# A change to a kernel

A Trainium2 kernel in raw Bass. Each change is traced through the code before it is run; then its result is given, and at the end why.

## The inputs

From the reference program:

~~~python
kernel_name = 'mk_cond_resid_d4_seqx_r4_9d0153'
~~~

The reference program's inputs, by name, type and shape:

~~~text
x: float32 [32, 64, 1024]
itok_B_78_3631: int32 [32]
itok_B_0_15: int32 [32]
itok_B_1_14: int32 [32]
itok_B_2_6: int32 [32]
L0_cond_log_dt: float32 [64]
L0_cond_C: float32 [64, 64, 2]
L0_cond_log_A_real: float32 [64, 64]
L0_cond_A_imag: float32 [64, 64]
L0_cond_D: float32 [64]
L1_cond_weight: float32 [16, 1024, 1024]
L2_cond_weight: float32 [16, 1024, 1024]
L3_cond_W_gate: float32 [2752, 1024]
L3_cond_W_up: float32 [2752, 1024]
L3_cond_W_down: float32 [1024, 2752]
L3_cond_A_gate: float32 [1, 16, 16, 1024]
L3_cond_B_gate: float32 [1, 16, 2752, 16]
L3_cond_A_up: float32 [1, 16, 16, 1024]
L3_cond_B_up: float32 [1, 16, 2752, 16]
L3_cond_A_down: float32 [1, 16, 16, 2752]
L3_cond_B_down: float32 [1, 16, 1024, 16]
~~~

## The kernel

This version passes the check below. Parts that the changes do not touch are left out, as marked.

~~~python
import math
from contextlib import ExitStack
import concourse.bass as bass
from concourse import mybir
F32 = mybir.dt.float32
F32R = mybir.dt.float32r
I32 = mybir.dt.int32
ALU = mybir.AluOpType
ACT = mybir.ActivationFunctionType
P = 128
B, H, L = 32, 64, 1024
LT = L // P
# ... lines 13 to 16 left out
CH = 8
NCHUNK = H // CH
AHEAD = 2
TG = 2
RING = 4
PAIRS = CH // TG
assert PAIRS == RING == 4
WC = 4
WK = LT // 2
WN = L // 2
NPICK = 16
STEPS = (B + NPICK) // 2
SPARE = 3
assert STEPS <= B
FF = 2752
FT = -(-FF // P)
HALF = FF % P
TILE = 512
NTILE = ROWS // TILE
TB = TILE // H
R = 16
NST = 2
SEQ = B // NST
GR = 4
GS = SEQ // GR
GC = GS * H
# ... lines 43 to 49 stand in the diff
A11, S2, A12, S1, S3, A22, S4 = range(7)
B11, T2, B21, T1, T3, T4, B22 = range(7)
K0, K1 = S3, S4
HI = [6, 0, 8, 1, 12, 10, 4]
LO = [7, 3, 9, 2, 13, 11, 5]
# ... lines 55 to 85 left out
def build(nc, ins, out):
    with ExitStack() as ctx:
        sem = lambda name: ctx.enter_context(nc.semaphore(name))
        def sb(stack, name, shape, dt=F32):
            return stack.enter_context(nc.sbuf_tensor(name, shape, dt))
# ... lines 91 to 93 left out
        lora_a = nc.dram_tensor("picked_a", [NST, GR, P, 2, GS, LT * R], F32).ap()
        lora_ad = nc.dram_tensor("picked_ad", [NST, P, SEQ, FT, R], F32).ap()
        lora_b = nc.dram_tensor("picked_b", [NST, FT, HALF, GR, 2, P], F32).ap()
        lora_bd = nc.dram_tensor("picked_bd", [NST, 2, 2, HALF, LT, P], F32).ap()
        Xs = ExitStack()
        X = sb(Xs, "X", [P, B + SPARE, LT, H])
        region = nc.sbuf_base
        REGION = 100 * 1024
        with ExitStack() as s:
# ... lines 103 to 135 left out
            found = sb(s, "found", [2, 5, STEPS])
# ... lines 137 to 143 left out
        with ExitStack() as s:
            parts = [sb(s, f"part{k}", [P, WK, WN], F32R) for k in range(4)]
# ... lines 146 to 152 stand in the diff
            sb(s, "gap", [P, (region + REGION - nc.sbuf_base) // 4])
            W = sb(s, "W", [P, WC, WK, WN])
        with ExitStack() as s:
            sb(s, "below_early", [P, (14 * KH + 12) * TILE])
# ... lines 157 to 162 stand in the diff
            s = ExitStack()
            if offset:
                sb(s, f"below_{above}", [P, offset // 4])
            return s
        with placed(0) as s:
            ahl = sb(s, "ahl", [P, 2, 2, TILE], F32R)
            lt = sb(s, "lt", [P, GR, 2, P], F32R)
            adraw = sb(s, "adraw", [P, SEQ, R])
# ... lines 171 to 174 left out
        with placed(OPS_AT) as s:
# ... lines 176 to 180 left out
            rows = [sb(s, f"rows{k}", [P, KH, TILE], F32R) for k in range(14)]
            raw = sb(s, "raw", [P, 4, TILE])
# ... lines 183 to 194 left out
        with placed(ROWS_AT, "rraw") as s:
            rraw = [sb(s, f"rraw{k}", [P, KH, TILE]) for k in range(14)]
# ... lines 197 to 221 left out
        u_in = [sem(f"u_in{i}") for i in range(RING)]
        toep_in = [sem(f"toep_in{i}") for i in range(RING)]
# ... lines 224 to 232 left out
        conv_done = sem("conv_done")
        conv_free = sem("conv_free")
        x1_done = sem("x1_done")
        w_in = [sem(f"w_in{i}") for i in range(WC)]
        table_ready = sem("table_ready")
        ident_set = sem("ident_set")
# ... lines 239 to 241 left out
        chunk_done = sem("chunk_done")
        rows_hi = sem("rows_hi")
        rows_cut = sem("rows_cut")
        prod_copied = sem("prod_copied")
        turned = sem("turned")
        half_turned = sem("half_turned")
        half_added = sem("half_added")
        step_added = sem("step_added")
        lora_out = sem("lora_out")
        rows_done = sem("rows_done")
        x_saved = [sem(f"x_saved{k}") for k in range(NST)]
        cleared = sem("cleared")
        group_in = [sem(f"group_in{g}") for g in range(GR)]
        araw_in = sem("araw_in")
# ... lines 256 to 261 left out
        t_raw = sem("t_raw")
# ... lines 263 to 273 left out
        ad_lo = sem("ad_lo")
        sums = sem("sums")
        op_hi = sem("op_hi")
        op_lo = sem("op_lo")
# ... lines 278 to 303 left out
        def _(sp):
            sp.dma_start(par[:], ins["params"]).then_inc(par_in, 16)
            sp.dma_start(drow[:], ins["D"]).then_inc(drow_in, 16)
            sp.dma_start(leni[:], ins["length"].to_broadcast([P, B])).then_inc(length_in, 16)
# ... lines 308 to 311 left out
            def load_inputs(g, i):
                chans = bass.ds(g * TG, TG)
                sp.dma_start(urev[:, i], ins["urev"][:, chans]).then_inc(u_in[i], 16)
                sp.dma_start(u[:, i], ins["u"][:, chans]).then_inc(u_in[i], 16)
            def load_toeplitz(g, i):
                base = kpad[bass.ds(g * TG, TG), 1:1 + L]
                src = bass.AP(tensor=base.tensor, offset=base.offset, ap=[[1, P], [KPAD, TG], [1, L]])
# ... lines 319 to 330 stand in the diff
            sp.wait_ge(k_out, 16)
            for q in range(RING):
                load_toeplitz(q, q)
            with sp.Fori(0, NCHUNK - 1) as c:
                for k in range(PAIRS):
                    reload(c, RING + k)
            for k in range(RING, PAIRS):
                reload(NCHUNK - 1, k)
            sp.wait_ge(table_ready, 1)
            before = 0
            for layer, w in enumerate((ins["w1"], ins["w2"])):
                count = sp.value_load(counts[layer:layer + 1, 0:1], min_val=B // 2, max_val=STEPS)
                with sp.Fori(0, count) as it:
                    pick = sp.value_load(table[layer:layer + 1, 0, bass.ds(it, 1)],
                                         min_val=0, max_val=NPICK - 1)
                    for c in range(WC):
                        sp.wait_ge(w_lo, (it + before) * WC + (c + 1))
                        sp.dma_start(W[:, c], w[bass.ds(pick, 1), c].rearrange("a p i o -> (a p) i o")
                                     ).then_inc(w_in[c], 16)
                before = before + count
            def load_projection(st, g):
# ... lines 352 to 354 left out
                else:
                    sp.dma_start(lraw[:].rearrange("p g c w -> p (g c w)"),
                                 lora_a[st, g].rearrange("p c s w -> p (c s w)")).then_inc(lraw_in, 16)
# ... lines 358 to 362 left out
            def load_down_ranks(st, u):
                sp.dma_start(adraw[:], lora_ad[st, :, :, bass.ds(u, 1)].rearrange("p s a r -> p s (a r)")
                             ).then_inc(adraw_in, 16)
            def load_quarter(k, u, ahead=0):
                sp.dma_start(raw[:, k], ins["wgu"][bass.ds(u * 4 + ((ahead - 1) * 4 + k), 1)]
                             .rearrange("a p w -> (a p) w")).then_inc(raw_in[k], 16)
            def first_loads():
                def group(g):
                    sp.dma_start(graw[:, g], lora_a[0, g].rearrange("p c s (l r) -> p (c s) l r", r=R)
                                 ).then_inc(group_in[g], 16)
                sp.wait_ge(lora_out, GATHERED)
                group(0)
                group(1)
                sp.wait_ge(w_lo, before * WC + 3)
                load_last()
                group(2)
# ... lines 379 to 383 left out
                for k in range(2):
                    part = slice(k * SEQ, (k + 1) * SEQ)
# ... lines 386 to 389 left out
            def load_last():
                for half in range(2):
                    sp.dma_start(raw[:, 2 + half], ins["wlast"][half]).then_inc(raw_in[2 + half], 16)
# ... lines 393 to 396 left out
            def load_rest(st):
# ... lines 398 to 407 left out
                load_down_ranks(st, 0)
            def store_acts(st, u):
                rows = HALF if isinstance(u, int) and u == 0 else P
                for j, (act_, ready) in enumerate(((s0, V_ACT0), (s1, V_ACT1))):
                    sp.wait_ge(evict, emptied(st, u, ready))
                    sp.dma_start(acts[st, j, bass.ds(u, 1), 0:rows].rearrange("a p w -> (a p) w"),
                                 act_[0:rows]).then_inc(act_out, 16)
            def next_ranks(st, u):
                sp.wait_ge(lt_lo, u + (st * FT + 1))
                load_ranks(st, u + 1)
            def next_quarters(st, u):
                sp.wait_ge(sums, u * 4 + (st * 4 * (FT - 1) + (3 if isinstance(u, int) and u == 0 else 2)))
                load_quarter(2, u, 2)
                sp.wait_ge(sums, u * 4 + (st * 4 * (FT - 1) + 3))
                for k, slot in ((0, A11), (1, A12), (3, A22)):
                    sp.wait_ge(op_lo, cut_count(st, u + 1, slot))
                    load_quarter(k, u, 2)
            def unit(st, u):
                store_acts(st, u - 1)
                next_ranks(st, u)
                sp.wait_ge(ad_lo, u + st * FT)
                load_down_ranks(st, u)
            def load_down(at, tile):
# ... lines 431 to 435 left out
                if f is not None:
                    sp.dma_start(wraw[:, m % 2], ins["wd"][f]).then_inc(wd_in[m % 2], 32)
                else:
                    sp.dma_start(wraw[0:HALF, m % 2], ins["wdh"]).then_inc(wd_in[m % 2], 16)
# ... lines 440 to 463 left out
            def load_rows(st, n):
                l, part = n // 9, n % 9
                place, j, half = ((HI[T2], 1, 0), (HI[T1], 0, 0), (LO[B11], 0, 0), (LO[B21], 0, 1), (LO[B22], 1, 1),
                                  (LO[T2], 1, 1), (LO[T4], 0, 1), (LO[T3], 1, 1), (HI[T3], 1, 0))[part]
                b0 = st * SEQ + j * TB
                sp.dma_start(rraw[place][:, l].rearrange("p (b h) -> p b h", h=H),
                             xs[:, b0:b0 + TB, half * KH + l]).then_inc(bop_in, 16)
            first_loads()
            for st in range(NST):
# ... lines 473 to 482 stand in the diff
                next_ranks(st, FT - 2)
                for at in range(2):
                    load_down(at, 2 * st)
                sp.wait_ge(ad_lo, (st + 1) * FT - 2)
                load_down_ranks(st, FT - 2)
                store_acts(st, FT - 2)
                sp.wait_ge(ad_lo, (st + 1) * FT - 1)
                load_down_ranks(st, FT - 1)
# ... lines 491 to 505 left out
                for at in range(NPAN):
                    load_down(at, 2 * st + 1)
                    load_acts(at, 2 * st + 1)
# ... lines 509 to 515 stand in the diff
            for k in range(LT // 2):
                mine = slice(2 * k, 2 * k + 2)
# ... lines 518 to 521 left out
        def _(pool):
# ... lines 523 to 538 left out
            pool.iota(steps[:], pattern=[[1, STEPS]], base=0, channel_multiplier=0,
                      allow_small_or_imprecise_dtypes=True).then_inc(consts, 1)
            for k in range(2):
                pool.iota(spare[:, k].rearrange("l (t u) -> l t u", u=2), pattern=[[0, STEPS // 2], [k, 2]],
# ... lines 543 to 546 left out
            pool.affine_select(out=tri[:], in_=tri[:], compare_op=ALU.is_ge, fill=0.0, base=-1,
                               pattern=[[1, B], [-1, B]], channel_multiplier=0).then_inc(consts, 1)
# ... lines 549 to 568 stand in the diff
            def store(tile):
                for k in range(2):
# ... lines 571 to 586 stand in the diff
            pool.wait_ge(mask_set, 1)
            pool.affine_select(out=wide, in_=wide, compare_op=ALU.is_ge, fill=0.0, base=0,
                               pattern=[[-R, TB], [0, H]], channel_multiplier=1).then_inc(mask_set, 1)
            pool.wait_ge(mask_set, 2)
            pool.affine_select(out=wide, in_=wide, compare_op=ALU.is_ge, fill=0.0, base=R - 1,
                               pattern=[[R, TB], [0, H]], channel_multiplier=-1).then_inc(mask_set, 1)
            pool.wait_ge(mask_set, 3)
            pool.tensor_copy(mask[HALF:P, 0:GC], mask[HALF:P, GC:TILE]).then_inc(mask_set, 1)
            pool.wait_ge(t3_raw, 1)
            pool.wait_ge(x_saved[0], 16)
# ... lines 597 to 602 stand in the diff
            store(1)
# ... lines 604 to 610 stand in the diff
            act.wait_ge(half_arg, 1)
            nc.scalar.activation(ex[:, 8:10], ex[:, 8:10], ACT.Sin).then_inc(half_sin, 1)
# ... lines 613 to 632 left out
            def cut_chunk(g, c):
                act.wait_ge(w_in[c], (g + 1) * 16)
                act.wait_ge(chunk_done, g * WC + (c + 1))
                nc.scalar.activation(wh[c][:], W[:, c], ACT.Copy).then_inc(w_hi, 1)
            def copy_product(g, o):
                act.wait_ge(chunk_done, g * WC + (o + 3 + WC))
                act.wait_ge(turned, g + 1)
                nc.scalar.activation(prod[:, o * WN:(o + 1) * WN], bank(o), ACT.Copy).then_inc(prod_copied, 1)
            def places(s):
                return [act.value_load(table[layer:layer + 1, 1 + k, bass.ds(s, 1)],
                                       min_val=0, max_val=B + SPARE - 1) for k in range(2)]
            def step_rows_hi(seqs, g, half):
                act.wait_ge(chunk_done, g * WC + (2 * half + 2))
# ... lines 646 to 650 left out
            def picked_step(it, g):
                cut_chunk(g, 0)
                seqs = places(it)
                act.wait_ge(step_added, g + 1)
# ... lines 655 to 657 left out
                cut_chunk(g, 2)
                copy_product(g - 1, 1)
                step_rows_hi(seqs, g, 1)
                cut_chunk(g, 3)
            act.wait_ge(table_ready, 1)
            act.wait_ge(k_out, NCHUNK * 16)
            base = 0
            for layer in range(2):
                count = act.value_load(counts[layer:layer + 1, 0:1], min_val=B // 2, max_val=STEPS)
# ... lines 667 to 675 stand in the diff
                    copy_product(base - 1, 0)
                    act.wait_ge(half_added, 1)
                    step_rows_hi(seqs, base, 0)
                    copy_product(base - 1, 1)
                    cut_chunk(base, 2)
                    act.wait_ge(step_added, base + 2)
                step_rows_hi(seqs, base, 1)
                if layer == 0:
                    cut_chunk(base, 2)
# ... lines 685 to 691 left out
            def by_rows(op):
                return op.rearrange("p l (b h) -> p b l h", h=H)
            def rows_in(st, j, half):
                b0 = st * SEQ + j * TB
                return X[:, b0:b0 + TB, half * KH:(half + 1) * KH]
            def operand_hi(i, src):
                copy(rows[HI[i]][:], src).then_inc(bop_hi, 1)
            def rows_hi_of(i, j, half):
                copy(by_rows(rows[HI[i]][:]), rows_in(0, j, half)).then_inc(bop_hi, 1)
# ... lines 701 to 705 left out
            def group_hi_of(g):
                act.wait_ge(group_in[g], 16)
                copy(group_hi[g].rearrange("p l (b r) -> p b l r", r=R), graw[:, g]).then_inc(ap_hi, 2)
            def raw_ready(count):
                act.wait_ge(t_raw, count)
# ... lines 711 to 809 left out
            def unit(st, u):
                if not isinstance(u, int):
                    copy_p1(st, u)
                    down_ranks_hi(st, u - 1, at_step(st, u - 1, AD))
                hi(st, u + 1, A11)
                if isinstance(u, int):
                    gate_t0(st, u)
                hi(st, u + 1, S2)
                if not isinstance(u, int):
                    gate_t0(st, u)
                hi(st, u + 1, A12)
                hi(st, u + 1, S1)
                hi(st, u + 1, S3)
                hi(st, u + 1, A22)
                act_t0(st, u)
                hi(st, u + 1, S4)
                gate_t1(st, u)
                ranks_hi(st, u + 1)
                act_t1(st, u)
# ... lines 829 to 867 left out
            act.wait_ge(w_lo, last_step * WC + (WC + 1))
            group_hi_of(1)
            copy_product(last_step, 0)
            act.wait_ge(w_lo, last_step * WC + (WC + 3))
# ... lines 872 to 878 left out
            rows_hi_of(B22, 1, 1)
            act.wait_ge(ap_done, 4)
# ... lines 881 to 890 stand in the diff
                    act.wait_ge(cleared, 2 * st + 2)
                    ranks_projected(st, 0)
# ... lines 893 to 944 left out
        def _(dve):
            V = nc.vector
            linked = [0]
            def link(ins, before=0):
                linked[0] += 1
                ins.then_inc(dve_link, 1)
                dve.wait_ge(dve_link, before + linked[0])
# ... lines 952 to 1028 left out
            def add_conv(c, i):
                q = c * PAIRS + i
                dve.wait_ge(conv_done, q + 1)
                mi = masked[:, i % 2].rearrange("p e l b -> p e (l b)")
                V.tensor_tensor(out=mi, in0=bank(i % RING).rearrange("p (e w) -> p e w", e=2),
                                in1=lmask[:].rearrange("p l b -> p (l b)").unsqueeze(1)
                                .to_broadcast([P, 2, LT * B]), op=ALU.mult).then_inc(conv_free, 1)
                dve.wait_ge(conv_free, q + (RING + 1))
                V.tensor_tensor(out=X[:, 0:B].rearrange("p b l h -> p h l b")[:, bass.ds(c * CH + 2 * i, 2)],
                                in0=masked[:, i % 2], in1=u[:, i % RING],
                                op=ALU.add).then_inc(x1_done, 1)
# ... lines 1040 to 1042 left out
            one = exi[:, 0].bitcast(F32)
# ... lines 1044 to 1105 left out
            def find_members():
# ... lines 1107 to 1109 left out
                link(V.reduce_sum(found[:, 2], pair[:, 0:STEPS], axis=mybir.AxisListType.X))
            def place_members():
                for k in range(2):
                    tt(hit[k][:], hit[k][:], over_b(seqs[:], STEPS), ALU.mult)
# ... lines 1114 to 1117 left out
                V.tensor_copy(table[:], found[:, 2:5]).then_inc(table_ready, 1)
# ... lines 1119 to 1127 stand in the diff
                quarter_turns(c + AHEAD, before)
                add_conv(c, 2)
# ... lines 1130 to 1138 stand in the diff
                                op=ALU.subtract).then_inc(w_lo, 1)
# ... lines 1140 to 1159 stand in the diff
                lts = slice(half * WK, (half + 1) * WK)
                for k, seq in enumerate(both):
                    dve.wait_ge(rows_hi, g * 4 + (2 * half + k + 1))
                    mine = slice(k * H, (k + 1) * H)
                    V.tensor_tensor(out=rl[:, lts, mine],
                                    in0=X[:, bass.ds(seq, 1), lts].rearrange("p a l h -> p (a l) h"),
                                    in1=rh[:, lts, mine].bitcast(F32), op=ALU.subtract).then_inc(rows_cut, 1)
            def turned_rows(seq, k, at, n):
                rows = X[:, bass.ds(seq, 1), at * WK:(at + n) * WK].rearrange("p a l h -> p (a l) h")
                return V.tensor_tensor(out=rows, in0=ps[:, TURN + at:TURN + at + n].rearrange(
                    "p c (l w) -> p (c l) w", w=2 * H)[:, :, k * H:(k + 1) * H], in1=rows, op=ALU.add)
            def add_step(s, g):
                for k, seq in enumerate(places(s, layer)):
                    dve.wait_ge(turned, g + 2)
                    ins_ = turned_rows(seq, k, 0, 2)
                ins_.then_inc(step_added, 1)
            def add_last_half(both, at, g):
                if at == 0:
                    dve.wait_ge(half_turned, layer + 1)
                else:
                    dve.wait_ge(turned, g + 2)
                for k, seq in enumerate(both):
                    ins_ = turned_rows(seq, k, at, 1)
                ins_.then_inc(half_added if at == 0 else step_added, 1)
            def picked_step(it, g):
                cut_chunk(g, 0)
                both = places(it, layer)
                step_rows_lo(both, g, 0)
                cut_chunk(g, 1)
                cut_chunk(g, 2)
                step_rows_lo(both, g, 1)
                add_step(it - 1, g - 1)
                cut_chunk(g, 3)
# ... lines 1193 to 1201 stand in the diff
                    step_rows_lo(both, base, 1)
                    cut_chunk(base, 2)
                    cut_chunk(base, 3)
                with dve.Fori(1, count) as it:
                    picked_step(it, base + it)
                last = places(count - 1, layer)
                base = base + count
                if layer == 0:
                    cut_chunk(base, 0)
                    cut_chunk(base, 1)
                if layer == 0:
                    add_last_half(last, 0, base - 1)
                    both = places(0, 1)
# ... lines 1215 to 1219 left out
            def sub(to, a, b):
                return V.tensor_tensor(out=to, in0=a, in1=b, op=ALU.subtract)
# ... lines 1222 to 1225 left out
            def by_rows(op):
                return op.rearrange("p l (b h) -> p b l h", h=H)
            def rows_in(j, half):
                b0 = j * TB
                return X[:, b0:b0 + TB, half * KH:(half + 1) * KH]
            def rows_lo_of(i, j, half, count):
                dve.wait_ge(bop_hi, count)
                sub(by_rows(rows[LO[i]][:]), rows_in(j, half), by_rows(rows[HI[i]][:]).bitcast(F32)).then_inc(bop_lo, 1)
            def block_lo_of(i, j, half, k, count):
                dve.wait_ge(bop_hi, count)
                b0 = j * TB
                one = lambda place: rows[place][:, k].rearrange("p (b h) -> p b h", h=H)
                sub(one(LO[i]), X[:, b0:b0 + TB, half * KH + k], one(HI[i]).bitcast(F32)).then_inc(bop_lo, 1)
            def operand_lo(i, src, count):
                dve.wait_ge(bop_hi, count)
                sub(rows[LO[i]][:], src, rows[HI[i]][:].bitcast(F32)).then_inc(bop_lo, 1)
            def group_lo_of(g):
                dve.wait_ge(ap_hi, 2 * g + 2)
                hi_, lo_ = (a.rearrange("p l (b r) -> p b l r", r=R) for a in (group_hi[g], group_lo[g]))
                sub(lo_, graw[:, g], hi_.bitcast(F32)).then_inc(ap_lo, 2)
            def projection_lo(st, g, half):
# ... lines 1247 to 1250 left out
                sub(lo_[:, :, mine], src[:, :, mine], hi_[:, :, mine].bitcast(F32)).then_inc(ap_lo, 1)
            def half_unit_lo(st):
# ... lines 1253 to 1255 left out
                sub(to[1], raw[:, 2], to[0].bitcast(F32)).then_inc(op_lo, 3)
                dve.wait_ge(op_hi, cut_count(st, 0, 6))
                sub(to[3], raw[:, 3], to[2].bitcast(F32)).then_inc(op_lo, 4)
# ... lines 1259 to 1263 left out
            def ranks_cut(st, j):
                dve.wait_ge(tm_hi, st * 2 + j + 1)
                for c in range(2):
                    own = slice(c * HALF, (c + 1) * HALF)
                    pair = lambda a: a[:, c, 2 * j:2 * j + 2].rearrange("p g w -> p (g w)")
                    last = sub(pair(tml[0:HALF]), sraw[own, 2 + j], pair(tmh[own]).bitcast(F32))
                last.then_inc(tm_lo, 1)
# ... lines 1271 to 1278 left out
            def add_weights(st, u):
# ... lines 1280 to 1285 left out
                dve.wait_ge(sums, done + 1)
                sub(sraw[:, 1], sraw[:, 0], raw[:, 0]).then_inc(sums, 1)
                dve.wait_ge(raw_in[1], u * 16 + st * (FT - 1) * 16)
                dve.wait_ge(sums, done + 3)
                sub(sraw[:, 3], raw[:, 1], sraw[:, 1]).then_inc(sums, 1)
            def lo(st, u, i):
                dve.wait_ge(op_hi, cut_count(st, u, i))
                src = raw[:, (A11, A12, -1, A22).index(i)] if i in (A11, A12, A22) else \
                    sraw[:, (S1, S2, S3, S4).index(i)]
                sub(opl[:, i], src, oph[:, i].bitcast(F32)).then_inc(op_lo, 1)
# ... lines 1296 to 1324 left out
            def v_lo0(st, u):
                dve.wait_ge(act_hi, u * 2 + (st * 2 * FT + 1))
                sub(ahl[:, 0, 1], s0, ahl[:, 0, 0].bitcast(F32)).then_inc(evict, 1)
# ... lines 1328 to 1336 left out
            def v_lo1(st, u):
                dve.wait_ge(act_hi, u * 2 + (st * 2 * FT + 2))
                sub(ahl[:, 1, 1], s1, ahl[:, 1, 0].bitcast(F32)).then_inc(evict, 1)
            def first_sums(st, k):
                done = st * 4 * (FT - 1)
                if k == 0:
                    dve.wait_ge(raw_in[2], 16 + (st * FT + 1) * 16)
                    dve.wait_ge(raw_in[3], 16 + (st * FT + 1) * 16)
                    add(sraw[:, 0], raw[:, 2], raw[:, 3]).then_inc(sums, 1)
                if k == 1:
                    dve.wait_ge(raw_in[0], 16 + st * (FT - 1) * 16)
                    dve.wait_ge(sums, done + 1)
                    sub(sraw[:, 1], sraw[:, 0], raw[:, 0]).then_inc(sums, 1)
                if k == 2:
                    dve.wait_ge(tm_lo, (st + 1) * 2)
                    sub(sraw[:, 2], raw[:, 0], raw[:, 2]).then_inc(sums, 1)
                    dve.wait_ge(raw_in[1], 16 + st * (FT - 1) * 16)
                    dve.wait_ge(sums, done + 2)
# ... lines 1355 to 1365 stand in the diff
                dve.wait_ge(evict, emptied(st, 0, V_U2))
                mul(s0[top], bank(BANK_F)[low], s0[top]).then_inc(evict, 7)
# ... lines 1368 to 1372 left out
                down_ranks_lo(st, 0)
                dve.wait_ge(act_hi, st * 2 * FT + 2)
# ... lines 1375 to 1380 stand in the diff
                lo(st, 1, A22)
                if st == 0:
                    operand_lo(T4, rraw[LO[T4]][:], 13)
                v_u2(st, 1)
                v_g0(st, 1)
                lo(st, 1, S4)
                v_silu0(st, 1)
                v_u4(st, 1)
                v_u3(st, 1)
                v_up1(st, 1)
# ... lines 1391 to 1398 stand in the diff
                lo(st, 2, 3)
                v_g1(st, 1)
                lo(st, 2, 4)
                v_silu1(st, 1)
                lo(st, 2, 5)
                v_act1(st, 1)
                lo(st, 2, 6)
                v_lo1(st, 1)
            def unit(st, u):
                ranks_lo(st, u)
                down_ranks_lo(st, u - 1)
                add_weights(st, u + 1)
                lo(st, u + 1, 0)
                v_u2(st, u)
                v_g0(st, u)
                lo(st, u + 1, 1)
                v_silu0(st, u)
                lo(st, u + 1, 2)
                v_u4(st, u)
                lo(st, u + 1, 3)
                v_u3(st, u)
                v_up1(st, u)
                lo(st, u + 1, 4)
                v_up0(st, u)
                v_act0(st, u)
                v_rank1(st, u)
                lo(st, u + 1, 5)
                v_lo0(st, u)
                v_g1(st, u)
                lo(st, u + 1, 6)
                v_silu1(st, u)
                v_act1(st, u)
                v_lo1(st, u)
            def weights_lo(at, tile):
                m = tile * NPAN + at
                dve.wait_ge(wd_hi, m + 1)
                sub(wdl[:, m % 2], wraw[:, m % 2], wdh[:, m % 2].bitcast(F32)).then_inc(wd_lo, 1)
            def acts_lo(at, tile):
# ... lines 1437 to 1440 left out
                sub(acb_l[:, q % 2], raw[:, q % 2], acb_h[:, q % 2].bitcast(F32)).then_inc(ac_lo, 1)
# ... lines 1442 to 1476 left out
            def add_tile(o, tile):
# ... lines 1478 to 1483 left out
                rows = resid[tile % 2][:, :, o]
                add(rows, bank(o).rearrange("p (b h) -> p b h", h=H), rows).then_inc(d_added, 1)
            dve.wait_ge(w_lo, base * WC + WC)
# ... lines 1487 to 1491 left out
            dve.wait_ge(step_added, base + 2)
            V.memset(tick[:, 6:7], 0.0).then_inc(rows_done, 1)
# ... lines 1494 to 1499 left out
            sub(by_rows(rraw[HI[T2]][:]), rows_in(1, 0), rows_in(0, 0)).then_inc(t_raw, 1)
# ... lines 1501 to 1526 stand in the diff
                last_unit(st)
                down_ranks(st)
# ... lines 1529 to 1533 left out
                for n in range(2, NPAN):
# ... lines 1535 to 1537 left out
                    if n == 2:
                        dve.wait_ge(bop_in, 36 * 16)
                        sub(rraw[HI[T2]][:], rraw[HI[T2]][:], rraw[HI[T1]][:]).then_inc(t_raw, 1)
# ... lines 1541 to 1548 left out
                    if n == 7:
                        dve.wait_ge(t_raw, 3)
                        sub(rraw[LO[T2]][:], rraw[LO[T2]][:], rraw[HI[T2]][:]).then_inc(t_raw, 1)
                    if n == 8:
                        dve.wait_ge(t_raw, 4)
                        sub(rraw[LO[T4]][:], rraw[LO[T4]][:], rraw[LO[T2]][:]).then_inc(t_raw, 1)
                    if n == 9:
                        dve.wait_ge(t_raw, 5)
                        operand_lo(T2, rraw[LO[T2]][:], 18)
                    if n == 10:
                        sub(rraw[LO[T3]][:], rraw[LO[T3]][:], rraw[HI[T3]][:]).then_inc(t_raw, 1)
# ... lines 1560 to 1575 left out
        def _(pe):
# ... lines 1577 to 1585 left out
            def convolve(c, i):
                pe.wait_ge(u_in[i % RING], (c * (PAIRS // RING) + (i // RING + 1)) * 32)
                pe.wait_ge(toep_in[i % RING], (c * (PAIRS // RING) + (i // RING + 1)) * 16)
                pe.wait_ge(conv_free, c * PAIRS + (i + 1))
                for e in range(TG):
                    rows = urev[:, i % RING, e].rearrange("p l b -> p (l b)")
# ... lines 1592 to 1610 left out
            def chunk(g, c, blocks=range(WK)):
                half, o = c // 2, c % 2
                if blocks[0] == 0:
                    pe.wait_ge(w_lo, g * WC + (c + 1 + WC))
# ... lines 1615 to 1620 left out
                if blocks[-1] == WK - 1:
                    last.then_inc(chunk_done, 1)
# ... lines 1623 to 1627 left out
            def turn_product(g):
                pe.wait_ge(prod_copied, g * 2 + 5)
                pe.wait_ge(step_added, g + 2)
                turn_half(0)
                turn_half(1).then_inc(turned, 1)
            def first_chunks():
# ... lines 1634 to 1638 left out
                for o in range(2):
                    pe.wait_ge(w_lo, WC + o + 1)
                    for k in range(WK):
                        mm(bank(o), lhsT=rh[:, k], rhs=wl[o][:, k], start=False, stop=False)
                    pe.wait_ge(rows_cut, 4)
                    for k in range(WK):
                        last = mm(bank(o), lhsT=rl[:, k], rhs=wh[o][:, k], start=False, stop=False)
                    last.then_inc(chunk_done, 1)
                pe.wait_ge(rows_cut, 6)
                chunk(0, 2)
                chunk(0, 3)
            def picked_step(g, first=False, last=False):
                pe.wait_ge(rows_cut, g * 4 + 4)
                pe.wait_ge(prod_copied, g * 2 + 2)
# ... lines 1653 to 1655 left out
                pe.wait_ge(prod_copied, g * 2 + 3)
                chunk(g, 1)
                pe.wait_ge(rows_cut, g * 4 + 6)
# ... lines 1659 to 1663 left out
                pe.wait_ge(prod_copied, g * 2 + 4)
                pe.wait_ge(step_added, g + 2)
                turn_half(0).then_inc(half_turned, 1)
# ... lines 1667 to 1680 stand in the diff
                base = base + count
                picked_step(base - 1, last=True)
# ... lines 1683 to 1686 left out
            def row_blocks(to, hi, lo, i, start=False, stop=False):
                for k in range(KH):
                    cols = slice(k * P, (k + 1) * P)
# ... lines 1690 to 1712 left out
            def first_rows():
                def both(first, half, i, k, start=False, stop=False):
# ... lines 1715 to 1780 left out
            def unit(st, u):
                first = isinstance(u, int)
                pe.wait_ge(op_lo, cut_count(st, u, A11))
                if not first:
                    pe.wait_ge(evict, emptied(st, u - 1, V_G0))
                blocks(bank(BANK_A), A11, B11, start=True, stop=True).then_inc(unit_step, 1)
                pe.wait_ge(op_lo, cut_count(st, u, S2))
                if first and st == 0:
                    pe.wait_ge(bop_lo, 11)
                if not first:
                    pe.wait_ge(evict, emptied(st, u - 1, V_U2))
                blocks(bank(BANK_B), S2, T2, start=True, stop=True).then_inc(unit_step, 1)
                pe.wait_ge(op_lo, cut_count(st, u, A12))
                pe.wait_ge(p1_copied, u + st * (FT - 1))
                blocks(bank(BANK_A), A12, B21, start=True).then_inc(unit_step, 1)
                pe.wait_ge(lt_lo, u + (st * FT + 1))
                add_ranks(BANK_A, 0, 0, True).then_inc(unit_step, 1)
                project_down(st, u - 1)
                pe.wait_ge(op_lo, cut_count(st, u, S1))
                pe.wait_ge(evict, emptied(st, u - 1, V_ACT1 if first else V_UP1))
                blocks(bank(BANK_D), S1, T1, start=True, stop=True).then_inc(unit_step, 1)
                pe.wait_ge(op_lo, cut_count(st, u, S3))
                if first and st == 0:
                    pe.wait_ge(bop_lo, 12)
                if not first:
                    pe.wait_ge(evict, emptied(st, u - 1, V_RANK1))
                blocks(bank(BANK_C), S3, T3, start=True, stop=True).then_inc(unit_step, 1)
                pe.wait_ge(op_lo, cut_count(st, u, A22))
                if first and st == 0:
                    pe.wait_ge(bop_lo, 13)
                if not first:
                    pe.wait_ge(evict, emptied(st, u - 1, V_UP0))
                blocks(bank(BANK_E), A22, T4, start=True).then_inc(unit_step, 1)
                add_ranks(BANK_E, 1, 0, True).then_inc(unit_step, 1)
                pe.wait_ge(evict, emptied(st, u, V_U3))
                add_ranks(BANK_C, 1, 1, True, start=True).then_inc(unit_step, 1)
                pe.wait_ge(op_lo, cut_count(st, u, S4))
                pe.wait_ge(evict, emptied(st, u - 1, V_G1))
                blocks(bank(BANK_F), S4, B22, start=True).then_inc(unit_step, 1)
                add_ranks(BANK_F, 0, 1, True).then_inc(unit_step, 1)
# ... lines 1821 to 1904 left out
def kernel(**inputs):
# ... lines 1906 to 1925 left out
    lora_b = np.stack([lb(f["L3_B_gate"]), lb(f["L3_B_up"])], axis=3)
# ... lines 1927 to 1947 left out
    ins = {k: nc.dram_tensor("in_" + k, v.shape, mybir.dt.from_np(v.dtype), kind="ExternalInput").ap()
# ... lines 1949 to 1954 left out
~~~

## The check

Each version is built for the chip and then run in the instruction-level simulator with its race detector on. The run must end, and the outputs must be finite and agree with the reference within bounds. A version can fail by a data race, a semaphore race, a deadlock, NaN or inf, wrong values, a read of memory that it has not written, or a refusal by the build. The simulator fills memory that was never written with NaN and refuses most reads of bytes that still belong to an earlier tile.

## Change 1, to the kernel above

~~~diff
--- before.py
+++ after.py
@@ -43,7 +43,8 @@
 KH = LT // 2
 OPS_AT = 32768
 ROWS_AT = OPS_AT + (18 * TILE + TILE) * 4
-GATHERED = SEQ * 4 * 16
+SPLIT = 8
+GATHERED = SEQ * 3 * 16
 TURN = 4
 CHUNK_LINKS = 12
 assert HALF == P // 2 and ROWS_AT == (B + SPARE) * LT * H * 4
@@ -146,7 +147,6 @@
             rh = sb(s, "rh", [P, LT, 2 * H], F32R)
             rl = sb(s, "rl", [P, LT, 2 * H], F32R)
             prod = sb(s, "prod", [2 * H, L])
-            ident = sb(s, "ident", [P, P])
             sb(s, "below_parts", [P, 6 * KH * TILE - (nc.sbuf_base - region) // 4])
             parts += [None, None] + [sb(s, f"part{k}", [P, WK, WN], F32R) for k in range(6, 10)]
             wh, wl = ([parts[k] for k in places] for places in (CHUNK_HI, CHUNK_LO))
@@ -157,6 +157,7 @@
             table = sb(s, "table", [2, 3, STEPS], I32)
             counts = sb(s, "counts", [2, 1], I32)
             tick = sb(s, "tick", [1, 8])
+            ident = sb(s, "ident", [P, P])
         Xs.close()
         floor = -(-nc.sbuf_base // 32) * 32
         def placed(offset, above="main"):
@@ -319,12 +320,12 @@
                 sp.dma_start(toep[:, i], src).then_inc(toep_in[i], 16)
             def reload(c, k):
                 q = c * PAIRS + k
-                sp.wait_ge(x1_done, q - (RING - 1))
-                load_inputs(q, k % RING)
                 sp.wait_ge(conv_done, q - (RING - 1))
                 if k == PAIRS:
                     sp.wait_ge(k_out, c * 16 + 32)
                 load_toeplitz(q, k % RING)
+                sp.wait_ge(x1_done, q - (RING - 1))
+                load_inputs(q, k % RING)
             for q in range(RING):
                 load_inputs(q, q)
             sp.wait_ge(zero_out, 16)
@@ -473,10 +474,17 @@
                 if st:
                     load_rest(st)
                 next_ranks(st, 0)
+                store_acts(st, 0)
                 next_quarters(st, 0)
-                unit(st, 1)
+                next_ranks(st, 1)
+                sp.wait_ge(ad_lo, 1 + st * FT)
+                load_down_ranks(st, 1)
                 next_quarters(st, 1)
-                with sp.Fori(2, FT - 2) as one:
+                with sp.Fori(2, SPLIT - 2) as one:
+                    unit(st, one)
+                    next_quarters(st, one)
+                sp.wait_ge(lora_out, 2 * GATHERED)
+                with sp.Fori(SPLIT - 2, FT - 2) as one:
                     unit(st, one)
                     next_quarters(st, one)
                 store_acts(st, FT - 3)
@@ -509,7 +517,7 @@
                     if at in (4, 8, 12, 16):
                         load_residual(2 * st + 1, at // 4 - 1)
                     if at == 14 and st == 0:
-                        sp.wait_ge(lora_out, 2 * GATHERED)
+                        sp.wait_ge(lora_out, 2 * GATHERED + SEQ * 4 * 16)
                         load_projection(1, 0)
                         load_projection(1, 1)
                         load_last()
@@ -549,20 +557,23 @@
             def picked(st, s):
                 at = 2 * B + st * SEQ + s
                 return bass.ds(pool.value_load(ins["ids"][0:1, at:at + 1], min_val=0, max_val=NPICK - 1), 1)
-            def gather_inner(st, s):
+            def gather_inner(st, s, units=slice(0, FT)):
                 one = picked(st, s)
                 g, k = s // GS, s % GS
-                pool.dma_start(lora_a[st, g, :, :, k], ins["lora_a"][one].rearrange("a p c w -> (a p) c w")
-                               ).then_inc(lora_out, 16)
-                pool.dma_start(lora_ad[st, :, s].rearrange("p u r -> p (u r)"),
-                               ins["lora_ad"][one].rearrange("a p w -> (a p) w")).then_inc(lora_out, 16)
-            def gather_outer(st, s):
+                if units.start == 0:
+                    pool.dma_start(lora_a[st, g, :, :, k], ins["lora_a"][one].rearrange("a p c w -> (a p) c w")
+                                   ).then_inc(lora_out, 16)
+                ranks = slice(units.start * R, units.stop * R)
+                pool.dma_start(lora_ad[st, :, s, units].rearrange("p u r -> p (u r)"),
+                               ins["lora_ad"][one, :, ranks].rearrange("a p w -> (a p) w")).then_inc(lora_out, 16)
+            def gather_outer(st, s, units=slice(0, FT)):
                 one = picked(st, s)
                 g, rows = s // GS, slice(s % GS * R, (s % GS + 1) * R)
-                pool.dma_start(lora_b[st, :, rows, g].rearrange("u r c w -> u r (c w)"),
-                               ins["lora_b"][one].rearrange("a u r w -> (a u) r w")).then_inc(lora_out, 16)
-                pool.dma_start(lora_bd[st, g // 2, g % 2, rows].rearrange("r o w -> r (o w)"),
-                               ins["lora_bd"][one].rearrange("a r o w -> (a r) (o w)")).then_inc(lora_out, 16)
+                pool.dma_start(lora_b[st, units, rows, g].rearrange("u r c w -> u r (c w)"),
+                               ins["lora_b"][one, units].rearrange("a u r w -> (a u) r w")).then_inc(lora_out, 16)
+                if units.stop == FT:
+                    pool.dma_start(lora_bd[st, g // 2, g % 2, rows].rearrange("r o w -> r (o w)"),
+                                   ins["lora_bd"][one].rearrange("a r o w -> (a r) (o w)")).then_inc(lora_out, 16)
             def clear(st):
                 pool.memset(tml[HALF:P].rearrange("p c g w -> p (c g w)").bitcast(F32), 0.0).then_inc(cleared, 1)
                 pool.memset(ahl[HALF:P].rearrange("p j h w -> p (j h w)").bitcast(F32), 0.0).then_inc(cleared, 1)
@@ -571,16 +582,15 @@
                     pool.wait_ge(d_added, tile * LT + (k + 1) * LT // 2)
                     mine = slice(k * LT // 2, (k + 1) * LT // 2)
                     pool.dma_start(out[tile, :, :, mine], resid[tile % 2][:, :, mine]).then_inc(y_out, 16)
-            for s in range(SEQ):
-                gather_inner(0, s)
-            for s in range(SEQ):
-                pool.wait_ge(conv_done, 2 * s + 1)
-                gather_outer(0, s)
-            pool.wait_ge(step_added, 2)
             pool.memset(ident[:], 0.0).then_inc(ident_set, 1)
             pool.wait_ge(ident_set, 1)
             pool.affine_select(out=ident[:], in_=ident[:], compare_op=ALU.not_equal, fill=1.0, base=0,
                                pattern=[[-1, P]], channel_multiplier=1).then_inc(ident_set, 1)
+            for s in range(SEQ):
+                gather_inner(0, s, slice(0, SPLIT))
+            for s in range(SEQ):
+                pool.wait_ge(conv_done, 2 * s + 1)
+                gather_outer(0, s, slice(0, SPLIT))
             pool.wait_ge(rows_done, 1)
             wide = mask[:].rearrange("p (b h) -> p b h", h=H)
             pool.memset(mask[:], 0.5).then_inc(mask_set, 1)
@@ -597,6 +607,9 @@
             pool.wait_ge(t4_raw, 1)
             clear(0)
             for s in range(SEQ):
+                gather_inner(0, s, slice(SPLIT, FT))
+                gather_outer(0, s, slice(SPLIT, FT))
+            for s in range(SEQ):
                 gather_inner(1, s)
                 gather_outer(1, s)
             store(0)
@@ -604,7 +617,7 @@
             pool.wait_ge(y_out, 64)
             clear(1)
             store(2)
-            pool.wait_ge(lora_out, 2 * GATHERED)
+            pool.wait_ge(lora_out, 2 * GATHERED + SEQ * 4 * 16)
             pool.wait_ge(y_out, 32 * (NTILE - 1))
         @block.scalar
         def _(act):
@@ -667,9 +680,9 @@
                 seqs = places(0)
                 if layer == 0:
                     cut_chunk(base, 0)
+                    cut_chunk(base, 1)
                     act.wait_ge(step_added, 2)
                     step_rows_hi(seqs, base, 0)
-                    cut_chunk(base, 1)
                 else:
                     cut_chunk(base, 0)
                     cut_chunk(base, 1)
@@ -881,10 +894,10 @@
             group_hi_of(3)
             raw_ready(1)
             operand_hi(T1, rraw[HI[T2]][:])
+            nc.scalar.activation(tick[:, 1:2], tick[:, 0:1], ACT.Sigmoid)
             raw_ready(2)
             act.wait_ge(bop_lo, 10)
             operand_hi(T2, rraw[LO[T2]][:])
-            nc.scalar.activation(tick[:, 1:2], tick[:, 0:1], ACT.Sigmoid)
             act.wait_ge(x_saved[0], 16)
             for st in range(NST):
                 if st:
@@ -1119,9 +1132,7 @@
             rank_sequences()
             add_d(1)
             setup_links = linked[0]
-            with dve.Fori(0, NCHUNK - AHEAD) as c:
-                linked[0] = setup_links
-                before = c * CHUNK_LINKS
+            def one_group(c, before=0):
                 add_conv(c, 0)
                 phases(c + AHEAD, before)
                 add_conv(c, 1)
@@ -1130,9 +1141,23 @@
                 powers(c + AHEAD, before)
                 add_conv(c, 3)
                 add_d(c + AHEAD)
+            LOOPED = 2
+            with dve.Fori(0, LOOPED) as c:
+                linked[0] = setup_links
+                one_group(c, c * CHUNK_LINKS)
                 assert linked[0] - setup_links == CHUNK_LINKS
-            linked[0] = setup_links + (NCHUNK - AHEAD) * CHUNK_LINKS
+            linked[0] = setup_links + LOOPED * CHUNK_LINKS
             stages = [number_steps, count_steps, find_members, place_members]
+            for c in range(LOOPED, NCHUNK - AHEAD):
+                one_group(c)
+                stages[c - LOOPED]()
+            for i in range(PAIRS):
+                add_conv(NCHUNK - 2, i)
+            dve.wait_ge(table_ready, 1)
+            V.memset(tick[:, 2:3], 0.0).then_inc(chunk_done, WC)
+            V.memset(tick[:, 7:8], 0.0).then_inc(turned, 1)
+            V.memset(tick[:, 5:6], 0.0).then_inc(rows_cut, 2)
+            V.memset(tick[:, 4:5], 0.0).then_inc(prod_copied, 3)
             def cut_chunk(g, c):
                 dve.wait_ge(w_hi, g * WC + (c + 1))
                 V.tensor_tensor(out=wl[c][:], in0=W[:, c], in1=wh[c][:].bitcast(F32),
@@ -1140,20 +1165,14 @@
             def places(s, at):
                 return [dve.value_load(table[at:at + 1, 1 + k, bass.ds(s, 1)],
                                        min_val=0, max_val=B + SPARE - 1) for k in range(2)]
-            for c in range(NCHUNK - AHEAD, NCHUNK):
-                for i in range(PAIRS):
-                    if (c, i) == (NCHUNK - 1, PAIRS - 1):
-                        count = dve.value_load(counts[0:1, 0:1], min_val=B // 2, max_val=STEPS)
-                        both = places(0, 0)
-                    add_conv(c, i)
-                    if c == NCHUNK - AHEAD:
-                        stages[i]()
-                    if (c, i) == (NCHUNK - 1, 0):
-                        dve.wait_ge(table_ready, 1)
-                        V.memset(tick[:, 2:3], 0.0).then_inc(chunk_done, WC)
-                        V.memset(tick[:, 7:8], 0.0).then_inc(turned, 1)
-                        V.memset(tick[:, 5:6], 0.0).then_inc(rows_cut, 2)
-                        V.memset(tick[:, 4:5], 0.0).then_inc(prod_copied, 3)
+            add_conv(NCHUNK - 1, 0)
+            add_conv(NCHUNK - 1, 1)
+            cut_chunk(0, 0)
+            add_conv(NCHUNK - 1, 2)
+            cut_chunk(0, 1)
+            count = dve.value_load(counts[0:1, 0:1], min_val=B // 2, max_val=STEPS)
+            both = places(0, 0)
+            add_conv(NCHUNK - 1, 3)
             dve.wait_ge(x1_done, H // TG)
             V.memset(tick[:, 3:4], 0.0).then_inc(step_added, 2)
             def step_rows_lo(both, g, half):
@@ -1193,9 +1212,7 @@
             base = 0
             for layer in range(2):
                 if layer == 0:
-                    cut_chunk(base, 0)
                     step_rows_lo(both, base, 0)
-                    cut_chunk(base, 1)
                 else:
                     count = dve.value_load(counts[layer:layer + 1, 0:1], min_val=B // 2, max_val=STEPS)
                 if layer == 0:
@@ -1355,11 +1372,11 @@
                     sub(sraw[:, 3], raw[:, 1], sraw[:, 1]).then_inc(sums, 1)
             def half_unit(st):
                 top, low = slice(0, HALF), slice(HALF, P)
-                lo(st, 1, A11)
+                first_sums(st, 0)
+                first_sums(st, 1)
                 if st == 0:
                     operand_lo(T2, rraw[LO[T2]][:], 11)
                 lo(st, 1, S2)
-                first_sums(st, 2)
                 lo(st, 1, A12)
                 dve.wait_ge(sig, st * 2 * FT + 1)
                 mul(s0[top], bank(BANK_F)[top], s0[top]).then_inc(evict, 1)
@@ -1375,6 +1392,7 @@
                 sub(ahl[top, 0, 1], s0[top], ahl[top, 0, 0].bitcast(F32))
                 sub(ahl[top, 1, 1], s1[top], ahl[top, 1, 0].bitcast(F32)).then_inc(evict, 1)
                 lo(st, 1, S1)
+                first_sums(st, 2)
                 if st == 0:
                     operand_lo(T3, rraw[LO[T3]][:], 12)
                 lo(st, 1, S3)
@@ -1391,8 +1409,8 @@
                 lo(st, 2, A11)
                 add_weights(st, 2)
                 v_up0(st, 1)
+                lo(st, 2, 1)
                 v_act0(st, 1)
-                lo(st, 2, 1)
                 v_rank1(st, 1)
                 lo(st, 2, 2)
                 v_lo0(st, 1)
@@ -1501,26 +1519,25 @@
             rows_lo_of(B22, 1, 1, 9)
             group_lo_of(3)
             operand_lo(T1, rraw[HI[T2]][:], 10)
-            dve.wait_ge(t_raw, 1)
-            sub(by_rows(rraw[LO[T2]][:]), rows_in(1, 1), by_rows(rraw[HI[T2]][:])).then_inc(t_raw, 1)
             dve.wait_ge(mask_set, 4)
             for st in range(NST):
                 if st:
                     dve.wait_ge(cleared, 2 * st + 2)
                 ranks_part(st, 0)
                 if st == 0:
+                    dve.wait_ge(t_raw, 1)
+                    sub(by_rows(rraw[LO[T2]][:]), rows_in(1, 1), by_rows(rraw[HI[T2]][:])).then_inc(t_raw, 1)
                     sub(by_rows(rraw[LO[T3]][:]), rows_in(1, 1), rows_in(1, 0)).then_inc(t3_raw, 1)
                     dve.wait_ge(t_raw, 2)
                     sub(by_rows(rraw[LO[T4]][:]), rows_in(0, 1), by_rows(rraw[LO[T2]][:])).then_inc(t4_raw, 1)
                     dve.wait_ge(t4_raw, 1)
-                first_sums(st, 0)
                 ranks_part(st, 1)
+                ranks_cut(st, 0)
                 ranks_lo(st, 0)
-                ranks_cut(st, 0)
-                first_sums(st, 1)
-                ranks_cut(st, 1)
                 if st == 0:
                     dve.wait_ge(x_saved[1], 16)
+                lo(st, 1, A11)
+                ranks_cut(st, 1)
                 half_unit(st)
                 with dve.Fori(2, FT - 1) as one:
                     unit(st, one)
@@ -1667,14 +1684,14 @@
                 chunk(g, 3, range(WK - 1, WK))
                 pe.wait_ge(prod_copied, g * 2 + 5)
                 turn_half(1).then_inc(turned, 1)
-            pe.wait_ge(ident_set, 2)
-            pe.wait_ge(table_ready, 1)
             base = 0
             for layer in range(2):
-                count = pe.value_load(counts[layer:layer + 1, 0:1], min_val=B // 2, max_val=STEPS)
                 if layer == 0:
                     first_chunks()
-                else:
+                    pe.wait_ge(ident_set, 2)
+                    pe.wait_ge(table_ready, 1)
+                count = pe.value_load(counts[layer:layer + 1, 0:1], min_val=B // 2, max_val=STEPS)
+                if layer:
                     picked_step(base, first=True)
                 with pe.Fori(1, count - 1) as it:
                     picked_step(base + it)
~~~

### Trace

1. The hunks in order.
- Constants: `SPLIT = 8`; `GATHERED` goes from `SEQ * 4 * 16` to `SEQ * 3 * 16`.
- `ident` moves from the parts scope to the scope that holds `table`, `counts` and `tick`.
- `reload` loads the Toeplitz slot before `u`/`urev`.
- SP unit loop: `store_acts(st, 0)` moves up; the Fori is split at `SPLIT - 2` around `sp.wait_ge(lora_out, 2 * GATHERED)`.
- SP tail: the wait before `load_projection(1, 0)` is now `2 * GATHERED + SEQ * 4 * 16`.
- Pool: the gathers take a `units` slice, `ident` is built first, and a second group for stack 0 precedes the gathers for stack 1. The final wait is changed.
- ACT: `cut_chunk(base, 1)` and the Sigmoid move earlier.
- DVE: two looped groups and four unrolled ones; seeds and chunk cuts 0 and 1 come earlier.
- DVE: `first_sums`, `lo`, `ranks_cut` and the LO[T2] subtraction are reordered.
- PE: the `ident_set` and `table_ready` waits move after `first_chunks()`.

2. Numbers. SEQ = 32/2 = 16, FT = ceil(2752/128) = 22, HALF = 64, NCHUNK = 8, PAIRS = 4, WC = 4, KH = 4.

3. Do the gather totals match? Group one: `gather_inner` with start 0 issues two DMAs and `gather_outer` with stop 8 issues one, so 3·16·16 = 768 = `GATHERED`. Group two: start 8 gives one and stop 22 gives two, another 768, total 1536. Stack 1 gives 4·16·16 = 1024, total 2560 = `2 * GATHERED + SEQ * 4 * 16`. The totals close exactly.

4. Does the split wait come early enough? In the first Fori the last trip is u = 5: `load_ranks(st, 6)` and down ranks 5, both in units 0..7. The second starts at 6, which loads ranks 7. Ranks 8 come at u = 7, after the wait. The thresholds in the loop are placed rightly if each threshold means what it says.

5. Can later increments meet the first wait, `sp.wait_ge(lora_out, GATHERED)` in `first_loads`? Pool issues group two only after `rows_done`, `x_saved[0]`, `t3_raw` and `t4_raw`. DVE raises `t4_raw` after `ranks_part(0, 0)`, which works on the projected ranks; those come from the groups loaded behind this SP wait. Group two therefore cannot be in flight at that wait.

6. Can they meet the second wait? Pool's printed order is contiguous: `gather_inner(0, s, slice(SPLIT, FT))`, `gather_outer(0, s, slice(SPLIT, FT))` for 16 sequences, then `gather_inner(1, s)`, `gather_outer(1, s)`. `picked` only does a `value_load`; no wait on `lora_out` lies between the loops, nor a wait on any signal that SP raises after its own wait. All increment one semaphore, `lora_out`.

7. Values: after group one 768. SP waits for 1536. At s = 15 of group two 48 DMAs are outstanding or done, and Pool goes straight on to stack 1, adding up to 1024. Suppose 47 of the 48 have fully landed, 768 + 752 = 1520, and one `lora_bd` or `lora_b` copy lacks some engine completions. One stack 1 copy can supply 16 and make 1536. The wait opens with a row of units 8..21 still unwritten.

8. Does the Pool queue itself order them? The Trainium skill's DMA page says up to 16 SDMA engines finish independently and that nothing orders DMAs across them. It also gives this exact arithmetic: two in-flight DMAs sharing a semaphore can let a threshold pass before the earlier one has landed. Issue order on Pool does not close it. In the version before, the wait at 2·1024 was the semaphore's final total, so every increment was needed; now 1536 is intermediate, with 64 more DMAs free to contribute. The finding stands: different increments can satisfy this wait, and the loads of `lora_b` and `lora_ad` for units from 8 on are thereby unordered with their writers.

9. Does the `reload` swap deadlock? The last q is 31: it waits `conv_done` 28 and `x1_done` 28. DVE reaches `x1_done` 28 at the end of group 6, before its seeds. PE needs both loads only for its own later slot. No cycle.

10. Do the early chunk cuts deadlock? DVE seeds `chunk_done` to 4, then `add_conv(7, 0)`, `add_conv(7, 1)`, then waits `w_hi` 1. ACT's cut 0 needs `w_in[0]` 16, which SP issues after its last reload and `table_ready`; both are behind DVE by then. Cut 1 is alike. Whether wl[0] and wl[1] overlap a live convolution buffer depends on omitted allocations around lines 103 to 145; no fault can be read from the print.

11. Link counts: the loop covers c = 0, 1 with `before = c * 12`; afterwards `linked[0]` is `setup_links + 24` and the unrolled groups use before = 0 while counting on. Stages get c − 2 = 0..3. The counts match.

12. Is `ident` safe in its new place? X takes 35·8·64·4 = 71680 B and `below_early` 68·512·4 = 139264 B, so it begins beyond 210944 B. `table` (288 B), small `counts` and `tick`, and `ident` (512 B) bring about 211.8 thousand bytes against about 208 KiB. W ends at region + 102400 + 32768 = region + 135168, below it, so there is no overlap. PE waits `ident_set` 2 before the turning steps.

13. DVE order in stack 0: `first_sums(st, 0)` adds raw[:, 2] and raw[:, 3] before S2 is cut; `first_sums(st, 2)` waits `tm_lo` 2, and both `ranks_cut` calls precede it. SP's `next_quarters(0)` waits `sums` 3, now after `store_acts(0)`, whose evictions do not depend on the unit 2 quarters. No cycle shows in the print.

14. Weighing: counts, links and visible orders hold. The one fault is the intermediate `lora_out` wait at 1536, with stack 1's gathers issued behind group two without any barrier. It is structural and does not depend on timing for a detector that considers possible increments. A data race on the DRAM tensors is its consequence, so the forecast is a semaphore race.

Verdict before the run: it fails with a semaphore race (chance of passing: 14 in 100).

### Result

The version failed with a data race.

~~~text
RaceCondition: Single-core race (core 0)
WRITE(raw) without proper synchronization with prior op READ(raw) which is DVE instruction #751, but this WRITE is only synchronized with DVE instructions through #750. The current op is SDMA packets on HWDGE queue of SP (qSPDynamicHW) engines 0,1,2,3,4,5,6,7,8,9,10,11,12,13,14,15 (#274 on engine 0).
Prior Instruction I-6346 : DVE TensorTensor wait:S[sums]>=2 out=[dt.float32@sraw_set+1536:[[2048, 128], [1, 512]]] in=[dt.float32@raw_set+512:[[2048, 128], [1, 512]], dt.float32@sraw_set+512:[[2048, 128], [1, 512]]] op=AluOpType.subtract  update:S[sums]++1
Current Instruction I-337 :  SP DMACopy wait:S[op_lo]>=10 out=[dt.float32@raw_set+512:[[2048, 128], [1, 512]]] in=[dt.float32@in_wgu_set+327680:[[512, 128], [1, 512]]] queue=qSPDynamicHW mode=Copy oob_is_err=True cce_op=AluOpType.bypass single_packet=False ant_dge_precooked=True  update:S[raw_in1]+=16
~~~

## Trying a fix

The DMA waiting for `op_lo` 10 is `next_quarters(0, 0)` refilling `raw[:, 1]` after A12 is cut. The prior reader, waiting for `sums` 2, is `sub(sraw[:, 3], raw[:, 1], sraw[:, 1])` in `first_sums(st, 2)`, which raises `sums` to 4. That call used to precede `lo(st, 1, A12)`, so count 10 covered it; the change puts it behind `lo(st, 1, S1)`, count 11. SP's other wait, `sums` 3, covers only the sum before it. SP therefore needs `sums` 4 for unit 0. Waiting there keeps the new DVE order; later units sum before their A12 cut. Steps 6 to 8 also show an open fault: stack 1 gathers can fill `lora_out` 1536. Pool must wait for that total before issuing them.

~~~diff
--- before.py
+++ after.py
@@ -420,5 +420,5 @@
                 sp.wait_ge(sums, u * 4 + (st * 4 * (FT - 1) + (3 if isinstance(u, int) and u == 0 else 2)))
                 load_quarter(2, u, 2)
-                sp.wait_ge(sums, u * 4 + (st * 4 * (FT - 1) + 3))
+                sp.wait_ge(sums, u * 4 + (st * 4 * (FT - 1) + (4 if isinstance(u, int) and u == 0 else 3)))
                 for k, slot in ((0, A11), (1, A12), (3, A22)):
                     sp.wait_ge(op_lo, cut_count(st, u + 1, slot))
@@ -610,4 +610,5 @@
                 gather_inner(0, s, slice(SPLIT, FT))
                 gather_outer(0, s, slice(SPLIT, FT))
+            pool.wait_ge(lora_out, 2 * GATHERED)
             for s in range(SEQ):
                 gather_inner(1, s)
~~~

Count 4 follows count 3 on DVE and needs only the first `raw[:, 1]` load, so the stricter SP wait closes the race without a cycle. Pool's wait needs only its own 96 gathers, and orders every stack 1 increment after the 1536 counted ones. No memory or total changes. The remaining risk is a later fault of the reordered DVE and ACT work in stack 1, where several lines are left out. Chance of passing: 77 in 100.

The patched version passed the check.

The run confirms that both hunks together pass; the version was not run on a chip. The `sums` wait cures the race and keeps the new DVE order, though `raw[:, 0]`, last read by the third sum, now also waits for the fourth. Pool's wait gives up overlap between group two and stack 1's gathers; a separate semaphore per group would keep it. No run tested that hunk alone, so its need is not proven by a message.

## Why change 1 failed

The rule comes from the message: an overwrite must be ordered after the last read, and a count on the reader's engine orders only what precedes that increment. Before the change, the old place of `first_sums(st, 2)` ahead of `lo(st, 1, A12)` protected `raw[:, 1]`, although no SP wait before the refill named the fourth sum. On a chip the refill could also replace `raw[:, 1]` mid-read, since only the semaphore orders SP's DMA against DVE; actual corruption is timing-dependent and not run.

The trace in hindsight. Step 13 stopped short. It noted that `next_quarters(0)` "waits `sums` 3" and looked only for a cycle. Numbering the four increments in the printed `first_sums`, then comparing the old and new place of `first_sums(st, 2)` against `lo(st, 1, A12)`, would have shown the fourth sum uncovered.

Steps 6 to 8 found a separate hazard: `lora_out` at 1536 is an intermediate value that stack 1's gathers can help to meet. The Trainium skill's DMA page, on two DMAs in flight sharing a semaphore, supports it. The first run stopped at the race on `raw`, and the patched version already held Pool back, so no message confirms it. With that wait, stack 1's increments are ordered after those that SP's wait counts. Step 14 erred in calling this the one fault and in saying that visible orders hold.

To carry over. When a read is moved past another increment, recheck each refill wait that relied on the old order: number the increments and confirm that the waits together cover every reader of that buffer.
